# A change to a kernel

A Trainium2 kernel in Tile. Each change is traced through the code before it is run; then its result is given, and at the end why.

## The inputs

From the reference program:

~~~python
kernel_name = 'mk_cond_resid_d2_seqx_r4_6b83bc'
~~~

The reference program's inputs, by name, type and shape:

~~~text
x: float32 [16, 256, 256]
cond_8: float32 [16, 8]
L0_cond_W_up: float32 [8, 512, 256]
L0_cond_b_up: float32 [8, 512]
L0_cond_W_gate: float32 [8, 512, 256]
L0_cond_b_gate: float32 [8, 512]
L0_cond_W_down: float32 [8, 256, 512]
L0_cond_b_down: float32 [8, 256]
L1_cond_skill_gate: float32 [8, 256, 1024]
L1_cond_skill_up: float32 [8, 256, 1024]
L1_cond_skill_down: float32 [8, 1024, 256]
L1_cond_shared_gate: float32 [256, 1024]
L1_cond_shared_up: float32 [256, 1024]
L1_cond_shared_down: float32 [1024, 256]
~~~

## The kernel

This version passes the check below.

~~~python
from contextlib import ExitStack
import concourse.bass as bass
import concourse.tile as tile
from concourse import mybir
from concourse._compat import with_exitstack
F32 = mybir.dt.float32
I32 = mybir.dt.int32
AF = mybir.ActivationFunctionType
ALU = mybir.AluOpType
AX = mybir.AxisListType
FLT_MAX = 3.4028234663852886e38
B, S, D, E = 16, 256, 256, 8
H0, H1 = 512, 1024
P = 128
KD = D // P
K0 = H0 // P
K1 = H1 // P
NPR = B // 2
N2 = 2 * S
W0 = KD * H0
W1 = KD * H1
OG = W0 + 2 * K0 + KD
OD = OG + W0
F0 = OD + W0
SCALE = 1.0 / 12
SPINS = 6
@with_exitstack
def kernel_body(
    ctx: ExitStack,
    tc: tile.TileContext,
    x: bass.AP,
    cond: bass.AP,
    w0: bass.AP,
    wg: bass.AP,
    wu: bass.AP,
    wd: bass.AP,
    sg: bass.AP,
    su: bass.AP,
    sd: bass.AP,
    out: bass.AP,
):
    nc = tc.nc
    SP = mybir.EngineType.SP
    const = ctx.enter_context(tc.tile_pool(name="const", bufs=1))
    w0p = ctx.enter_context(tc.tile_pool(name="w0p", bufs=3))
    w1p = ctx.enter_context(tc.tile_pool(name="w1p", bufs=3))
    work = ctx.enter_context(tc.tile_pool(name="work", bufs=3))
    ps = ctx.enter_context(tc.tile_pool(name="ps", bufs=2, space=bass.MemoryType.PSUM))
    ctx.enter_context(tc.manual_schedule(engines={SP}))
    lg = const.tile([P, B, E], F32, name="lg")
    nc.sync.dma_start(lg.rearrange("p b e -> p (b e)"), cond.partition_broadcast(P))
    xs = [const.tile([P, KD, N2], F32, name=f"x_{pr}") for pr in range(NPR)]
    nc.sync.dma_start(xs[0], x[0])
    shared = [const.tile([P, W1], F32, name=f"{n}_sb") for n in ("sg", "su", "sd")]
    idle = const.tile([P, N2], F32, name="idle")
    nc.vector.memset(idle, 1.0)
    spin = ps.tile([P, N2], F32, tag="pg", name="spin")
    for _ in range(SPINS):
        nc.tensor.matmul(spin, lhsT=idle[:, :P], rhs=idle, start=True, stop=True)
    em8 = const.tile([P, E], F32, name="em8")
    for e in range(E):
        nc.vector.memset(em8[:, e : e + 1], float(e - E))
    em8b = em8.unsqueeze(1).to_broadcast([P, B, E])
    def over_experts(t):
        return t.unsqueeze(2).to_broadcast([P, B, E])
    def first_largest(t, k):
        m = const.tile([P, B], F32, name=f"m_{k}")
        nc.vector.tensor_reduce(m, t, AX.X, ALU.max)
        cand = const.tile([P, B, E], F32, name=f"cand_{k}")
        nc.vector.tensor_tensor(cand, t, over_experts(m), ALU.is_equal)
        nc.vector.tensor_tensor(cand, cand, em8b, ALU.mult)
        at = const.tile([P, B], F32, name=f"at_{k}")
        nc.vector.tensor_reduce(at, cand, AX.X, ALU.min)
        hot = const.tile([P, B, E], F32, name=f"hot_{k}")
        nc.vector.tensor_tensor(hot, em8b, over_experts(at), ALU.is_equal)
        idx = const.tile([P, B], I32, name=f"idx_{k}")
        nc.vector.tensor_scalar(idx, at, float(E), float(E - 1), ALU.add, ALU.min)
        return m, hot, idx
    m1, hot1, idx1 = first_largest(lg, 0)
    lg2 = const.tile([P, B, E], F32, name="lg2")
    nc.vector.tensor_scalar(lg2, hot1, -2.0, 1.0, ALU.mult, ALU.add)
    nc.vector.scalar_tensor_tensor(lg2, lg2, FLT_MAX, lg, ALU.mult, ALU.min)
    _, hot2, idx2 = first_largest(lg2, 1)
    idxs = (idx1, idx2)
    rw = const.tile([P, B, E], F32, name="rw")
    nc.vector.tensor_tensor(rw, lg, over_experts(m1), ALU.subtract)
    nc.scalar.activation(rw, rw, AF.Exp)
    tot = const.tile([P, B], F32, name="tot")
    nc.vector.tensor_reduce(tot, rw, AX.X, ALU.add)
    nc.vector.reciprocal(tot, tot)
    nc.vector.tensor_tensor(rw, rw, over_experts(tot), ALU.mult)
    wts = const.tile([P, 2, B], F32, name="wts")
    pick = const.tile([P, B, E], F32, name="pick")
    for k, hot in enumerate((hot1, hot2)):
        nc.vector.tensor_tensor(pick, rw, hot, ALU.mult)
        nc.vector.tensor_reduce(wts[:, k, :], pick, AX.X, ALU.add)
    den = const.tile([P, B], F32, name="den")
    nc.vector.tensor_tensor(den, wts[:, 0, :], wts[:, 1, :], ALU.add)
    nc.vector.reciprocal(den, den)
    wsc = const.tile([P, 2, B], F32, name="wsc")
    for k in range(2):
        nc.vector.tensor_tensor(wts[:, k, :], wts[:, k, :], den, ALU.mult)
    nc.vector.tensor_scalar(wsc, wts, SCALE, None, ALU.mult)
    nc.vector.scalar_tensor_tensor(wts, wts, 1.0 - SCALE, wsc, ALU.mult, ALU.add)
    def expert(k, b):
        return nc.values_load(
            idxs[k][0:1, b : b + 1],
            engines=[SP],
            min_val=0,
            max_val=E - 1,
            skip_runtime_bounds_check_because="the index is a minimum over -8..0 plus 8, held to at most 7",
        )
    def l0_up(b):
        pr, cols = b // 2, bass.ts(b % 2, S)
        w = w0p.tile([P, F0], F32, tag="w0", name=f"w0_{b}")
        src = w0[bass.ds(expert(0, b), 1)].rearrange("e p f -> (e p) f")
        for lo, hi in ((0, OG), (OG, OD), (OD, F0)):
            nc.sync.dma_start(w[:, lo:hi], src[:, lo:hi])
        if b % 2 == 0 and pr + 1 < NPR:
            nc.sync.dma_start(xs[pr + 1], x[pr + 1])
        if b >= B - 3:
            nc.sync.dma_start(shared[b - B + 3], (sg, su, sd)[b - B + 3])
        wup = w[:, 0:W0].rearrange("p (c h) -> p c h", c=KD)
        wgt = w[:, OG:OD].rearrange("p (c h) -> p c h", c=KD)
        bu = w[:, W0 : W0 + K0]
        bg = w[:, W0 + K0 : W0 + 2 * K0]
        hid = work.tile([P, K0, S], F32, tag="hid", name=f"hid_{b}", bufs=2)
        for hh in range(K0 // 2):
            pu = ps.tile([P, 2, S], F32, tag="pg", name=f"pu_{b}_{hh}")
            pg = ps.tile([P, 2, S], F32, tag="pu", name=f"pg_{b}_{hh}")
            for dst, wt in ((pu, wup), (pg, wgt)):
                for j in range(2):
                    for c in range(KD):
                        nc.tensor.matmul(
                            dst[:, j, :],
                            lhsT=wt[:, c, bass.ts(2 * hh + j, P)],
                            rhs=xs[pr][:, c, cols],
                            start=(c == 0),
                            stop=(c == KD - 1),
                        )
            sil = work.tile([P, 2, S], F32, tag="gel", name=f"sil_{b}_{hh}")
            for j in range(2):
                h = 2 * hh + j
                nc.scalar.activation(
                    sil[:, j, :], pu[:, j, :], AF.Silu, bias=bu[:, h : h + 1]
                )
                nc.vector.scalar_tensor_tensor(
                    hid[:, h, :], pg[:, j, :], bg[:, h : h + 1], sil[:, j, :],
                    ALU.add, ALU.mult,
                )
        return b, w, hid
    def l0_down(b, w, hid):
        pr, cols = b // 2, bass.ts(b % 2, S)
        wdn = w[:, OD:F0].rearrange("p (c d) -> p c d", c=K0)
        bd = w[:, W0 + 2 * K0 : OG]
        for c in range(KD):
            po = ps.tile([P, N2], F32, tag=f"po{c}", name=f"po0_{b}_{c}")
            for h in range(K0):
                nc.tensor.matmul(
                    po[:, :S],
                    lhsT=wdn[:, h, bass.ts(c, P)],
                    rhs=hid[:, h, :],
                    start=(h == 0),
                    stop=(h == K0 - 1),
                )
            xv = xs[pr][:, c, cols]
            nc.vector.scalar_tensor_tensor(
                xv, po[:, :S], bd[:, c : c + 1], xv, ALU.add, ALU.add
            )
    pending = None
    for b in range(B):
        now = l0_up(b)
        if pending is not None:
            l0_down(*pending)
        pending = now
    l0_down(*pending)
    def l1_weights(b, k):
        i = expert(k, b)
        ws = []
        for name, src in (("wg", wg), ("wu", wu), ("wd", wd)):
            t = w1p.tile([P, W1], F32, tag=name, name=f"{name}_{b}_{k}")
            nc.sync.dma_start(t, src[bass.ds(i, 1)].rearrange("e p f -> (e p) f"))
            ws.append(t)
        return ws
    def l1_units():
        for pr in range(NPR):
            for i in range(K1):
                yield pr, [i], None, None, shared
            for b in (2 * pr, 2 * pr + 1):
                for k in range(2):
                    ws = l1_weights(b, k)
                    for i in range(0, K1, 2):
                        yield pr, [i, i + 1], b, k, ws
    def l1_up(n, pr, chunks, b, k, ws):
        cols = bass.ds(0, N2) if b is None else bass.ts(b % 2, S)
        width = N2 if b is None else S
        pg = ps.tile([P, N2], F32, tag="pg", name=f"pg1_{n}")
        pu = ps.tile([P, N2], F32, tag="pu", name=f"pu1_{n}")
        for dst, w in ((pg, ws[0]), (pu, ws[1])):
            wt = w.rearrange("p (c h) -> p c h", c=KD)
            for j, i in enumerate(chunks):
                for c in range(KD):
                    nc.tensor.matmul(
                        dst[:, bass.ts(j, width)],
                        lhsT=wt[:, c, bass.ts(i, P)],
                        rhs=xs[pr][:, c, cols],
                        start=(c == 0),
                        stop=(c == KD - 1),
                    )
        gel = work.tile([P, N2], F32, tag="gel", name=f"gel_{n}")
        act = work.tile([P, N2], F32, tag="act", name=f"act_{n}")
        nc.scalar.activation(gel, pg, AF.Gelu_apprx_tanh)
        if b is None:
            nc.vector.tensor_tensor(act, gel, pu, ALU.mult)
        else:
            nc.vector.scalar_tensor_tensor(
                act, gel, wts[:, k, b : b + 1], pu, ALU.mult, ALU.mult
            )
        return act
    outs = {}
    def l1_down(act, pr, chunks, b, k, ws):
        wt = ws[2].rearrange("p (i d) -> p i d", i=K1)
        cols = slice(0, N2) if b is None else slice((b % 2) * S, (b % 2 + 1) * S)
        width = N2 if b is None else S
        if b is None and chunks[0] == 0:
            outs[pr] = [
                ps.tile([P, N2], F32, tag=f"po{c}", name=f"po1_{pr}_{c}")
                for c in range(KD)
            ]
        for j, i in enumerate(chunks):
            for c in range(KD):
                nc.tensor.matmul(
                    outs[pr][c][:, cols],
                    lhsT=wt[:, i, bass.ts(c, P)],
                    rhs=act[:, bass.ts(j, width)],
                    start=(b is None and i == 0),
                    stop=(b == 2 * pr + 1 and k == 1 and i == K1 - 1),
                )
        if b == 2 * pr + 1 and k == 1 and chunks[-1] == K1 - 1:
            y = work.tile([P, KD, N2], F32, tag="y", name=f"y_{pr}", bufs=2)
            for c in range(KD):
                nc.vector.tensor_tensor(y[:, c, :], outs[pr][c], xs[pr][:, c, :], ALU.add)
                nc.gpsimd.dma_start(out[pr, :, c, :], y[:, c, :])
    pending = None
    for n, unit in enumerate(l1_units()):
        act = l1_up(n, *unit)
        if pending is not None:
            l1_down(*pending)
        pending = (act, *unit)
    l1_down(*pending)
def kernel(**inputs):
    import numpy as np
    import concourse.bacc as bacc
    from concourse.bass_utils import run_bass_kernel_spmd
    a = {k: np.asarray(v) for k, v in inputs.items()}
    def rows(w):
        *lead, r, f = w.shape
        w = w.reshape(*lead, r // P, P, f)
        w = np.swapaxes(w, -3, -2)
        return np.ascontiguousarray(w).reshape(*lead, P, (r // P) * f)
    def bias(v):
        return rows(v[..., None])
    w0 = np.concatenate(
        [
            rows(np.swapaxes(a["L0_cond_W_up"], 1, 2)),
            bias(a["L0_cond_b_up"]),
            bias(a["L0_cond_b_gate"]),
            bias(a["L0_cond_b_down"]),
            rows(np.swapaxes(a["L0_cond_W_gate"], 1, 2)),
            rows(np.swapaxes(a["L0_cond_W_down"], 1, 2)),
        ],
        axis=-1,
    )
    x = a["x"].reshape(NPR, N2, KD, P).transpose(0, 3, 2, 1)
    arrays = {
        "x_dram": x,
        "cond_dram": a["cond_8"].reshape(1, B * E),
        "w0_dram": w0,
        "wg_dram": rows(a["L1_cond_skill_gate"]),
        "wu_dram": rows(a["L1_cond_skill_up"]),
        "wd_dram": rows(a["L1_cond_skill_down"]),
        "sg_dram": rows(a["L1_cond_shared_gate"]),
        "su_dram": rows(a["L1_cond_shared_up"]),
        "sd_dram": rows(a["L1_cond_shared_down"]),
    }
    arrays = {k: np.ascontiguousarray(v) for k, v in arrays.items()}
    nc = bacc.Bacc("TRN2", target_bir_lowering=False, num_devices=1)
    args = [
        nc.dram_tensor(k, v.shape, mybir.dt.from_np(v.dtype), kind="ExternalInput").ap()
        for k, v in arrays.items()
    ]
    args.append(
        nc.dram_tensor("out_dram", (NPR, P, KD, N2), F32, kind="ExternalOutput").ap()
    )
    with tile.TileContext(nc) as tc:
        kernel_body(tc, *args)
    r = run_bass_kernel_spmd(nc, [arrays], core_ids=[0])
    y = r.results[0]["out_dram"]
    return np.ascontiguousarray(y.transpose(0, 3, 2, 1)).reshape(B, S, D)
~~~

## The check

Each version is built for the chip and then run in the instruction-level simulator with its race detector on. The run must end, and the outputs must be finite and agree with the reference within bounds. A version can fail by a data race, a semaphore race, a deadlock, NaN or inf, wrong values, a read of memory that it has not written, or a refusal by the build. The simulator fills memory that was never written with NaN and refuses most reads of bytes that still belong to an earlier tile. Tile gives a tile its slot at its first write; tiles of one tag take their slots in the order in which the code first writes them, while other ready work may be reordered; a deadlock over slots is found when the kernel is built. The race detector takes semaphore waits and drains, with what follows from them, as order. Queue order serves between TensorE's matmuls and transposes, except in the row-tile case below; on another engine it does not order a compute instruction's write after an earlier compute instruction's read, whatever the distance. It also counts as data races, when nothing orders them, two engines on one PSUM bank and 32-partition quadrant, reads included; two matmuls from different row tiles of one tiling mode into one bank and quadrant; and two Pool instructions in which different Q7 cores both read or both write the same 16 partitions, the cores being counted from each operand's start partition. A wait on an engine's compute instruction covers its earlier compute instructions. Most reads of SBUF or PSUM bytes last written under another tensor's name are refused, padding included.

## Change 1, to the kernel above

~~~diff
--- before.py
+++ after.py
@@ -14,16 +14,31 @@
 P = 128
 KD = D // P
 K0 = H0 // P
-K1 = H1 // P
+KP = H1 // P // 2
 NPR = B // 2
+NA = 2 * B
+NP2 = (NA - E) // 2
 N2 = 2 * S
 W0 = KD * H0
-W1 = KD * H1
 OG = W0 + 2 * K0 + KD
-OD = OG + W0
-F0 = OD + W0
+F0 = OG + W0
 SCALE = 1.0 / 12
 SPINS = 6
+STEPS = (
+    ("X", "A11", "B11"),
+    ("Y", "A12", "B21"),
+    ("X", "S2", "T2"),
+    ("Q", "S1", "nT1"),
+    ("X", "nS3", "nT3"),
+    ("Y", "A22", "nT4"),
+    ("Q", "nS4", "B22"),
+)
+OPENS = (True, True, False, True, False, True, False)
+A_AT = {"A11": 0, "A12": 1, "A21": 2, "A22": 3}
+S_AT = {"S1": 0, "S2": 1, "nS3": 2, "nS4": 3}
+C11, C21, C12, C22 = range(4)
+B_AT = {"B11": 0, "B21": 1, "T2": 2, "B22": 3, "nT1": 4, "nT3": 5, "nT4": 6}
+UP, SINGLE_UP = 2, 8
 @with_exitstack
 def kernel_body(
     ctx: ExitStack,
@@ -31,103 +46,170 @@
     x: bass.AP,
     cond: bass.AP,
     w0: bass.AP,
-    wg: bass.AP,
-    wu: bass.AP,
+    w0d: bass.AP,
+    wq: bass.AP,
     wd: bass.AP,
-    sg: bass.AP,
-    su: bass.AP,
-    sd: bass.AP,
     out: bass.AP,
 ):
     nc = tc.nc
-    SP = mybir.EngineType.SP
+    SP, POOL = mybir.EngineType.SP, mybir.EngineType.Pool
+    ctx.enter_context(tc.manual_schedule())
     const = ctx.enter_context(tc.tile_pool(name="const", bufs=1))
-    w0p = ctx.enter_context(tc.tile_pool(name="w0p", bufs=3))
-    w1p = ctx.enter_context(tc.tile_pool(name="w1p", bufs=3))
-    work = ctx.enter_context(tc.tile_pool(name="work", bufs=3))
+    wp = ctx.enter_context(tc.tile_pool(name="wp", bufs=2))
+    work = ctx.enter_context(tc.tile_pool(name="work", bufs=2))
+    dram = ctx.enter_context(tc.tile_pool(name="dram", bufs=1, space=bass.MemoryType.DRAM))
     ps = ctx.enter_context(tc.tile_pool(name="ps", bufs=2, space=bass.MemoryType.PSUM))
-    ctx.enter_context(tc.manual_schedule(engines={SP}))
+    x1d = dram.tile([B, P, KD, S], F32, name="x1d")
+    def bank(tag, name):
+        return ps.tile([P, N2], F32, tag=tag, name=name, bufs=1 if tag in "AB" else 2)
+    def square(name):
+        return work.tile([P, NA, NA], F32, tag="c", name=name)
     lg = const.tile([P, B, E], F32, name="lg")
     nc.sync.dma_start(lg.rearrange("p b e -> p (b e)"), cond.partition_broadcast(P))
-    xs = [const.tile([P, KD, N2], F32, name=f"x_{pr}") for pr in range(NPR)]
-    nc.sync.dma_start(xs[0], x[0])
-    shared = [const.tile([P, W1], F32, name=f"{n}_sb") for n in ("sg", "su", "sd")]
-    idle = const.tile([P, N2], F32, name="idle")
+    def x_load(pr):
+        t = work.tile([P, KD, N2], F32, tag="x0", name=f"x_{pr}", bufs=3)
+        nc.sync.dma_start(t, x[pr])
+        return t
+    xs = {0: x_load(0)}
+    idle = work.tile([P, N2], F32, tag="cp", name="idle", bufs=6)
     nc.vector.memset(idle, 1.0)
-    spin = ps.tile([P, N2], F32, tag="pg", name="spin")
+    spin = bank("Y", "spin")
     for _ in range(SPINS):
         nc.tensor.matmul(spin, lhsT=idle[:, :P], rhs=idle, start=True, stop=True)
     em8 = const.tile([P, E], F32, name="em8")
     for e in range(E):
         nc.vector.memset(em8[:, e : e + 1], float(e - E))
     em8b = em8.unsqueeze(1).to_broadcast([P, B, E])
+    num = const.tile([P, NA], F32, name="num")
+    for i in range(NA):
+        nc.gpsimd.memset(num[:, i : i + 1], float(i))
     def over_experts(t):
         return t.unsqueeze(2).to_broadcast([P, B, E])
+    ats = const.tile([P, NA], F32, name="ats")
+    idx1 = const.tile([P, B], I32, name="idx1")
+    def as_index(dst, src, shift, most):
+        nc.vector.tensor_scalar(dst, src, float(shift), float(most), ALU.add, ALU.min)
     def first_largest(t, k):
         m = const.tile([P, B], F32, name=f"m_{k}")
         nc.vector.tensor_reduce(m, t, AX.X, ALU.max)
         cand = const.tile([P, B, E], F32, name=f"cand_{k}")
         nc.vector.tensor_tensor(cand, t, over_experts(m), ALU.is_equal)
         nc.vector.tensor_tensor(cand, cand, em8b, ALU.mult)
-        at = const.tile([P, B], F32, name=f"at_{k}")
+        at = ats[:, bass.ts(k, B)]
         nc.vector.tensor_reduce(at, cand, AX.X, ALU.min)
-        hot = const.tile([P, B, E], F32, name=f"hot_{k}")
-        nc.vector.tensor_tensor(hot, em8b, over_experts(at), ALU.is_equal)
-        idx = const.tile([P, B], I32, name=f"idx_{k}")
-        nc.vector.tensor_scalar(idx, at, float(E), float(E - 1), ALU.add, ALU.min)
-        return m, hot, idx
-    m1, hot1, idx1 = first_largest(lg, 0)
-    lg2 = const.tile([P, B, E], F32, name="lg2")
-    nc.vector.tensor_scalar(lg2, hot1, -2.0, 1.0, ALU.mult, ALU.add)
-    nc.vector.scalar_tensor_tensor(lg2, lg2, FLT_MAX, lg, ALU.mult, ALU.min)
-    _, hot2, idx2 = first_largest(lg2, 1)
-    idxs = (idx1, idx2)
-    rw = const.tile([P, B, E], F32, name="rw")
-    nc.vector.tensor_tensor(rw, lg, over_experts(m1), ALU.subtract)
-    nc.scalar.activation(rw, rw, AF.Exp)
-    tot = const.tile([P, B], F32, name="tot")
-    nc.vector.tensor_reduce(tot, rw, AX.X, ALU.add)
-    nc.vector.reciprocal(tot, tot)
-    nc.vector.tensor_tensor(rw, rw, over_experts(tot), ALU.mult)
-    wts = const.tile([P, 2, B], F32, name="wts")
-    pick = const.tile([P, B, E], F32, name="pick")
-    for k, hot in enumerate((hot1, hot2)):
-        nc.vector.tensor_tensor(pick, rw, hot, ALU.mult)
-        nc.vector.tensor_reduce(wts[:, k, :], pick, AX.X, ALU.add)
-    den = const.tile([P, B], F32, name="den")
-    nc.vector.tensor_tensor(den, wts[:, 0, :], wts[:, 1, :], ALU.add)
-    nc.vector.reciprocal(den, den)
-    wsc = const.tile([P, 2, B], F32, name="wsc")
-    for k in range(2):
-        nc.vector.tensor_tensor(wts[:, k, :], wts[:, k, :], den, ALU.mult)
-    nc.vector.tensor_scalar(wsc, wts, SCALE, None, ALU.mult)
-    nc.vector.scalar_tensor_tensor(wts, wts, 1.0 - SCALE, wsc, ALU.mult, ALU.add)
-    def expert(k, b):
+        return m, at
+    m1, at1 = first_largest(lg, 0)
+    as_index(idx1, at1, E, E - 1)
+    exs_i = const.tile([P, NA], I32, name="exs_i")
+    bs_i = const.tile([P, NA], I32, name="bs_i")
+    wsort = const.tile([P, NA], F32, name="wsort")
+    nwsort = const.tile([P, NA], F32, name="nwsort")
+    def choices():
+        hot = [const.tile([P, B, E], F32, name=f"hot_{k}") for k in range(2)]
+        nc.vector.tensor_tensor(hot[0], em8b, over_experts(at1), ALU.is_equal)
+        lg2 = const.tile([P, B, E], F32, name="lg2")
+        nc.vector.tensor_scalar(lg2, hot[0], -2.0, 1.0, ALU.mult, ALU.add)
+        nc.vector.scalar_tensor_tensor(lg2, lg2, FLT_MAX, lg, ALU.mult, ALU.min)
+        _, at2 = first_largest(lg2, 1)
+        nc.vector.tensor_tensor(hot[1], em8b, over_experts(at2), ALU.is_equal)
+        nc.vector.tensor_scalar(ats, ats, float(-E), -1.0, ALU.max, ALU.min)
+        rw = const.tile([P, B, E], F32, name="rw")
+        nc.vector.tensor_tensor(rw, lg, over_experts(m1), ALU.subtract)
+        nc.scalar.activation(rw, rw, AF.Exp)
+        tot = const.tile([P, B], F32, name="tot")
+        nc.vector.tensor_reduce(tot, rw, AX.X, ALU.add)
+        nc.vector.reciprocal(tot, tot)
+        nc.vector.tensor_tensor(rw, rw, over_experts(tot), ALU.mult)
+        wts = const.tile([P, 2, B], F32, name="wts")
+        for k in range(2):
+            nc.vector.tensor_tensor(hot[k], rw, hot[k], ALU.mult)
+            nc.vector.tensor_reduce(wts[:, k, :], hot[k], AX.X, ALU.add)
+        den = const.tile([P, B], F32, name="den")
+        nc.vector.tensor_tensor(den, wts[:, 0, :], wts[:, 1, :], ALU.add)
+        nc.vector.reciprocal(den, den)
+        wsc = const.tile([P, 2, B], F32, name="wsc")
+        for k in range(2):
+            nc.vector.tensor_tensor(wts[:, k, :], wts[:, k, :], den, ALU.mult)
+        nc.vector.tensor_scalar(wsc, wts, SCALE, None, ALU.mult)
+        nc.vector.scalar_tensor_tensor(wts, wts, 1.0 - SCALE, wsc, ALU.mult, ALU.add)
+        return wts.rearrange("p k b -> p (k b)")
+    def rows_of(t):
+        return t.unsqueeze(2).to_broadcast([P, NA, NA])
+    def cols_of(t):
+        return t.unsqueeze(1).to_broadcast([P, NA, NA])
+    def small(name):
+        return const.tile([P, NA], F32, name=name)
+    def order_of_work(wts):
+        tt, red = nc.vector.tensor_tensor, nc.vector.tensor_reduce
+        ab = square("ab")
+        rank, count, base, left, pos, t = map(small, ("rank", "count", "base", "left", "pos", "t"))
+        paired = small("paired")
+        tt(ab, rows_of(ats), cols_of(ats), ALU.is_equal)
+        red(count, ab, AX.X, ALU.add)
+        low = square("low")
+        tt(low, rows_of(num), cols_of(num), ALU.is_gt)
+        tt(ab, ab, low, ALU.mult)
+        red(rank, ab, AX.X, ALU.add)
+        ci = const.tile([P, NA], I32, name="ci")
+        nc.vector.tensor_copy(ci, count)
+        nc.vector.tensor_single_scalar(ci, ci, -2, ALU.bitwise_and)
+        nc.vector.tensor_copy(count, ci)
+        tt(paired, rank, count, ALU.is_lt)
+        tt(ab, rows_of(ats), cols_of(ats), ALU.is_gt)
+        tt(ab, ab, cols_of(paired), ALU.mult)
+        red(base, ab, AX.X, ALU.add)
+        tt(base, base, rank, ALU.add)
+        nc.vector.tensor_scalar(left, paired, -1.0, 1.0, ALU.mult, ALU.add)
+        tt(low, low, cols_of(left), ALU.mult)
+        red(t, low, AX.X, ALU.add)
+        n_paired = const.tile([P, 1], F32, name="n_paired")
+        red(n_paired, paired, AX.X, ALU.add)
+        nc.vector.tensor_scalar(t, t, n_paired, None, ALU.add)
+        tt(base, base, t, ALU.subtract)
+        tt(base, base, paired, ALU.mult)
+        tt(pos, base, t, ALU.add)
+        at = square("at")
+        tt(at, rows_of(num), cols_of(pos), ALU.is_equal)
+        def sorted_(dst, v):
+            got = square("got")
+            tt(got, at, v, ALU.mult)
+            red(dst, got, AX.X, ALU.add)
+        sorted_(t, cols_of(ats))
+        as_index(exs_i, t, E, E - 1)
+        nb = num[:, :B].unsqueeze(1).unsqueeze(1).to_broadcast([P, NA, 2, B])
+        got = square("got")
+        tt(got.rearrange("p s (k b) -> p s k b", k=2), at.rearrange("p s (k b) -> p s k b", k=2), nb, ALU.mult)
+        red(t, got, AX.X, ALU.add)
+        as_index(bs_i, t, 0, B - 1)
+        sorted_(wsort, cols_of(wts))
+        nc.vector.tensor_scalar(nwsort, wsort, -1.0, None, ALU.mult)
+    def held(t, i, most, engine=SP):
         return nc.values_load(
-            idxs[k][0:1, b : b + 1],
-            engines=[SP],
+            t[0:1, i : i + 1],
+            engines=[engine],
             min_val=0,
-            max_val=E - 1,
-            skip_runtime_bounds_check_because="the index is a minimum over -8..0 plus 8, held to at most 7",
+            max_val=most,
+            skip_runtime_bounds_check_because="held between 0 and the largest index when it is made",
         )
-    def l0_up(b):
+    def l0_load(b):
+        e = held(idx1, b, E - 1)
+        w = work.tile([P, F0], F32, tag="c", name=f"w0_{b}")
+        src = w0[bass.ds(e, 1)].rearrange("e p f -> (e p) f")
+        for lo, hi in ((0, OG), (OG, F0)):
+            nc.sync.dma_start(w[:, lo:hi], src[:, lo:hi])
+        wdn = wp.tile([P, W0], F32, tag="d", name=f"w0d_{b}")
+        nc.sync.dma_start(wdn, w0d[bass.ds(e, 1)].rearrange("e p f -> (e p) f"))
+        return w, wdn
+    def l0_up(b, w):
         pr, cols = b // 2, bass.ts(b % 2, S)
-        w = w0p.tile([P, F0], F32, tag="w0", name=f"w0_{b}")
-        src = w0[bass.ds(expert(0, b), 1)].rearrange("e p f -> (e p) f")
-        for lo, hi in ((0, OG), (OG, OD), (OD, F0)):
-            nc.sync.dma_start(w[:, lo:hi], src[:, lo:hi])
-        if b % 2 == 0 and pr + 1 < NPR:
-            nc.sync.dma_start(xs[pr + 1], x[pr + 1])
-        if b >= B - 3:
-            nc.sync.dma_start(shared[b - B + 3], (sg, su, sd)[b - B + 3])
         wup = w[:, 0:W0].rearrange("p (c h) -> p c h", c=KD)
-        wgt = w[:, OG:OD].rearrange("p (c h) -> p c h", c=KD)
+        wgt = w[:, OG:F0].rearrange("p (c h) -> p c h", c=KD)
         bu = w[:, W0 : W0 + K0]
         bg = w[:, W0 + K0 : W0 + 2 * K0]
-        hid = work.tile([P, K0, S], F32, tag="hid", name=f"hid_{b}", bufs=2)
+        hid = work.tile([P, K0, S], F32, tag="bt", name=f"hid_{b}", bufs=7)
         for hh in range(K0 // 2):
-            pu = ps.tile([P, 2, S], F32, tag="pg", name=f"pu_{b}_{hh}")
-            pg = ps.tile([P, 2, S], F32, tag="pu", name=f"pg_{b}_{hh}")
+            pu = bank("X", f"pu_{b}_{hh}").rearrange("p (j s) -> p j s", j=2)
+            pg = bank("Q", f"pg_{b}_{hh}").rearrange("p (j s) -> p j s", j=2)
             for dst, wt in ((pu, wup), (pg, wgt)):
                 for j in range(2):
                     for c in range(KD):
@@ -138,7 +220,7 @@
                             start=(c == 0),
                             stop=(c == KD - 1),
                         )
-            sil = work.tile([P, 2, S], F32, tag="gel", name=f"sil_{b}_{hh}")
+            sil = work.tile([P, 2, S], F32, tag="cp", name=f"sil_{b}_{hh}", bufs=6)
             for j in range(2):
                 h = 2 * hh + j
                 nc.scalar.activation(
@@ -148,13 +230,13 @@
                     hid[:, h, :], pg[:, j, :], bg[:, h : h + 1], sil[:, j, :],
                     ALU.add, ALU.mult,
                 )
-        return b, w, hid
-    def l0_down(b, w, hid):
+        return hid
+    def l0_down(b, w, wdn, hid):
         pr, cols = b // 2, bass.ts(b % 2, S)
-        wdn = w[:, OD:F0].rearrange("p (c d) -> p c d", c=K0)
+        wdn = wdn.rearrange("p (c d) -> p c d", c=K0)
         bd = w[:, W0 + 2 * K0 : OG]
         for c in range(KD):
-            po = ps.tile([P, N2], F32, tag=f"po{c}", name=f"po0_{b}_{c}")
+            po = bank("AB"[c], f"po0_{b}_{c}")
             for h in range(K0):
                 nc.tensor.matmul(
                     po[:, :S],
@@ -167,87 +249,297 @@
             nc.vector.scalar_tensor_tensor(
                 xv, po[:, :S], bd[:, c : c + 1], xv, ALU.add, ALU.add
             )
+        nc.gpsimd.dma_start(x1d[b], xs[pr][:, :, cols])
+        nc.gpsimd.dma_start(out[b], xs[pr][:, :, cols])
+    class Unit:
+        def __init__(self, n, experts=None, batches=None, at=None):
+            self.n, self.at = n, at
+            self.fixed_expert, self.fixed_batches = experts, batches
+            self.width = 1 if at is not None and at >= 2 * NP2 else 2
+            self.q, self.s = {}, {}
+        def expert(self):
+            if self.fixed_expert is not None:
+                return self.fixed_expert
+            if not hasattr(self, "e"):
+                self.e = held(exs_i, self.at, E - 1)
+            return self.e
+        def batch(self, t, engine=SP):
+            if self.fixed_batches is not None:
+                return self.fixed_batches[t]
+            return held(bs_i, self.at + t, B - 1, engine)
+        def weight(self, t, sign=1):
+            if self.at is None:
+                return None
+            v = wsort if sign > 0 else nwsort
+            return v[:, self.at + t : self.at + t + 1]
+        def load_q(self, j):
+            t = wp.tile([P, 2, 4, P], F32, tag="q", name=f"q_{self.n}_{j}", bufs=6)
+            src = wq[bass.ds(self.expert(), 1), j].rearrange("e p f -> (e p) f")
+            nc.sync.dma_start(t.rearrange("p m k h -> p (m k h)"), src)
+            self.q[j] = t
+        def load_d(self):
+            t = wp.tile([P, 4, KP, P], F32, tag="d", name=f"d_{self.n}")
+            src = wd[bass.ds(self.expert(), 1)].rearrange("e p f -> (e p) f")
+            nc.sync.dma_start(t.rearrange("p k j h -> p (k j h)"), src)
+            self.d = t
+        def load_x(self):
+            t = work.tile([P, 7, S], F32, tag="xt", name=f"xt_{self.n}")
+            for i in range(self.width):
+                src = x1d[bass.ds(self.batch(i), 1)].rearrange("b p c s -> (b p) c s")
+                nc.sync.dma_start(t[:, 2 * i : 2 * i + 2, :], src)
+            self.xt = t
+        def sums_x(self):
+            if self.width == 2:
+                self.sums_b(self.xt)
+                self.x = {n: self.xt[:, i, :] for n, i in B_AT.items()}
+        @staticmethod
+        def sums_b(t):
+            tt = nc.vector.tensor_tensor
+            tt(t[:, 4:6, :], t[:, 0:3:2, :], t[:, 2:4, :], ALU.subtract)
+            tt(t[:, 2, :], t[:, C22, :], t[:, 4, :], ALU.add)
+            tt(t[:, 6, :], t[:, C21, :], t[:, 2, :], ALU.subtract)
+        @staticmethod
+        def sums_a(a, s):
+            tt = nc.gpsimd.tensor_tensor
+            tt(s("S1"), a("A21"), a("A22"), ALU.add)
+            tt(s("S2"), s("S1"), a("A11"), ALU.subtract)
+            tt(s("nS3"), a("A21"), a("A11"), ALU.subtract)
+            tt(s("nS4"), s("S2"), a("A12"), ALU.subtract)
+        def sums_q(self, j):
+            if self.width == 2:
+                s = wp.tile([P, 2, 4, P], F32, tag="s", name=f"s_{self.n}_{j}", bufs=5)
+                q = self.q[j]
+                self.sums_a(lambda n: q[:, :, A_AT[n], :], lambda n: s[:, :, S_AT[n], :])
+                self.s[j] = s
+        def sums_d(self):
+            if self.width == 2:
+                s = wp.tile([P, 4, KP, P], F32, tag="ds", name=f"ds_{self.n}")
+                d = self.d
+                self.sums_a(lambda n: d[:, A_AT[n]], lambda n: s[:, S_AT[n]])
+                self.ds = s
+        def add_out(self, ys):
+            first = None
+            for t in range(self.width):
+                dst = out[bass.ds(self.batch(t, POOL), 1)].rearrange("b p c s -> (b p) c s")
+                ins = nc.gpsimd.dma_start(dst, ys[:, :, t, :], accum_op=ALU.add)
+                first = first or ins
+    class Pair(Unit):
+        def start(self):
+            self.banks, self.copies, self.c, self.acts = {}, {}, {}, []
+        def copy(self, j, n):
+            t = work.tile([P, N2], F32, tag="cp", name=f"{n}_{self.n}_{j}", bufs=6)
+            nc.scalar.activation(t, self.banks["X", j], AF.Copy)
+            self.copies[n, j] = t
+        def combine(self, j, block, n, tag, op):
+            nc.vector.tensor_tensor(
+                self.c[j][:, block].rearrange("p m s -> p (m s)"),
+                self.copies[n, j], self.banks[tag, j], op,
+            )
+        def up(self, j, k):
+            tag, a, b = STEPS[k]
+            if k == 0:
+                self.c[j] = work.tile([P, 4, 2, S], F32, tag="c", name=f"c_{self.n}_{j}")
+            if OPENS[k]:
+                self.banks[tag, j] = bank(tag, f"{tag}_{self.n}_{j}_{k}")
+            for m in range(2):
+                nc.tensor.matmul(
+                    self.banks[tag, j][:, bass.ts(m, S)],
+                    lhsT=self.q[j][:, m, A_AT[a], :] if a in A_AT else self.s[j][:, m, S_AT[a], :],
+                    rhs=self.x[b],
+                    start=OPENS[k] and m == 0,
+                    stop=True,
+                    skip_group_check=True,
+                )
+            if k == 0:
+                self.copy(j, "u1")
+            elif k == 1:
+                self.combine(j, C11, "u1", "Y", ALU.add)
+            elif k == 2:
+                self.copy(j, "u2")
+            elif k == 4:
+                self.copy(j, "u3")
+                self.combine(j, C22, "u3", "Q", ALU.subtract)
+            elif k == 5:
+                self.combine(j, C21, "u3", "Y", ALU.add)
+            elif k == 6:
+                self.combine(j, C12, "u2", "Q", ALU.subtract)
+        def act(self, j):
+            c = self.c[j]
+            nc.scalar.activation(c[:, :, 0, :], c[:, :, 0, :], AF.Gelu_apprx_tanh)
+            t = work.tile([P, 7, S], F32, tag="bt", name=f"bt_{self.n}_{j}", bufs=7)
+            nc.vector.tensor_tensor(t[:, 0:4, :], c[:, :, 0, :], c[:, :, 1, :], ALU.mult)
+            self.acts.append(t)
+        def act_sums(self, j):
+            self.sums_b(self.acts[j])
+        def down(self, k):
+            tag, a, b = STEPS[k]
+            if k == 0:
+                self.ys = work.tile([P, KD, 2, S], F32, tag="ys", name=f"ys_{self.n}")
+            if OPENS[k]:
+                self.banks[tag] = bank({"X": "A", "Q": "B", "Y": "Y"}[tag], f"d{tag}_{self.n}_{k}")
+            src = self.d[:, A_AT[a]] if a in A_AT else self.ds[:, S_AT[a]]
+            d = self.banks[tag][:, :S]
+            for j in range(KP):
+                nc.tensor.matmul(
+                    d,
+                    lhsT=src[:, j, :],
+                    rhs=self.acts[j][:, B_AT[b], :],
+                    start=OPENS[k] and j == 0,
+                    stop=j == KP - 1,
+                    skip_group_check=True,
+                )
+            def early(block):
+                t = work.tile([P, S], F32, tag="dz", name=f"dz_{self.n}_{block}", bufs=4)
+                w = self.weight(block // 2)
+                nc.scalar.activation(t, self.banks["X"][:, :S], AF.Copy, scale=1.0 if w is None else w)
+                self.copies[block] = t
+            def late(block, tag, sign):
+                t, src = self.copies[block], self.banks[tag][:, :S]
+                dst = self.ys[:, block % 2, block // 2, :]
+                w = self.weight(block // 2, sign)
+                if w is None:
+                    nc.vector.tensor_tensor(dst, t, src, ALU.add if sign > 0 else ALU.subtract)
+                else:
+                    nc.vector.scalar_tensor_tensor(dst, src, w, t, ALU.mult, ALU.add)
+            if k == 0:
+                early(C11)
+            elif k == 1:
+                late(C11, "Y", 1)
+            elif k == 2:
+                early(C12)
+            elif k == 4:
+                early(C22)
+                early(C21)
+                late(C22, "Q", -1)
+            elif k == 5:
+                late(C21, "Y", 1)
+            elif k == 6:
+                late(C12, "Q", -1)
+                self.add_out(self.ys)
+        def run(self, line):
+            self.start()
+            for j in range(KP):
+                line.quarter()
+                line.main(UP, lambda j=j: self.up(j, 0))
+                line.main(UP, lambda j=j: self.up(j, 1))
+                for k in (2, 3, 4, 5):
+                    line.main(UP, lambda j=j, k=k: self.up(j, k))
+                line.later(2 * UP, lambda j=j: self.up(j, 6))
+                line.later(3 * UP, lambda j=j: self.act(j))
+                line.later(6 * UP, lambda j=j: self.act_sums(j))
+            for k in range(7):
+                line.later(18 + 6 * k, lambda k=k: self.down(k))
+            line.later(18 + 6 * 7, lambda: None)
+    class Single(Unit):
+        def up(self, j):
+            pg, pu = bank("X", f"pg_{self.n}_{j}"), bank("Q", f"pu_{self.n}_{j}")
+            for m, dst in enumerate((pg, pu)):
+                for half in range(2):
+                    for c in range(KD):
+                        nc.tensor.matmul(
+                            dst[:, bass.ts(half, S)],
+                            lhsT=self.q[j][:, m, 2 * half + c, :],
+                            rhs=self.xt[:, c, :],
+                            start=(c == 0),
+                            stop=(c == KD - 1),
+                        )
+            gel = work.tile([P, N2], F32, tag="cp", name=f"gel_{self.n}_{j}", bufs=6)
+            act = work.tile([P, N2], F32, tag="cp", name=f"act_{self.n}_{j}", bufs=6)
+            nc.scalar.activation(gel, pg, AF.Gelu_apprx_tanh)
+            nc.vector.tensor_tensor(act, gel, pu, ALU.mult)
+            self.acts.append(act)
+        def down(self, j):
+            if j == 0:
+                self.po = bank("Y", f"po_{self.n}")
+            for half in range(2):
+                for c in range(KD):
+                    nc.tensor.matmul(
+                        self.po[:, bass.ts(c, S)],
+                        lhsT=self.d[:, 2 * c + half, j, :],
+                        rhs=self.acts[j][:, bass.ts(half, S)],
+                        start=(j == 0 and half == 0 and c == 0),
+                        stop=(j == KP - 1 and half == 1),
+                        skip_group_check=True,
+                    )
+            if j == KP - 1:
+                ys = work.tile([P, KD, 1, S], F32, tag="ys", name=f"ys_{self.n}")
+                nc.scalar.activation(
+                    ys.rearrange("p c t s -> p (c t s)"), self.po, AF.Copy, scale=self.weight(0)
+                )
+                self.add_out(ys)
+        def run(self, line):
+            self.acts = []
+            for j in range(KP):
+                line.quarter()
+                line.main(SINGLE_UP, lambda j=j: self.up(j))
+                line.later(SINGLE_UP, lambda j=j: self.down(j))
+            line.later(SINGLE_UP, lambda: None)
+    units = [Pair(0, E, (0, 1))]
+    units += [Pair(1 + i, at=2 * i) for i in range(NP2)]
+    units += [Single(1 + NP2 + i, at=2 * NP2 + i) for i in range(NA - 2 * NP2)]
+    units += [Pair(len(units) + i, E, (2 * i, 2 * i + 1)) for i in range(1, NPR)]
+    quarters = [(u, j) for u in units for j in range(KP)]
+    Q_AHEAD, S_AHEAD = 5, 3
+    class Line:
+        def __init__(self):
+            self.clock, self.waiting, self.at = 0, [], -1
+        def main(self, time, f):
+            f()
+            self.clock += time
+            self.flush(self.clock)
+        def later(self, after, f):
+            self.waiting.append((self.clock + after, len(self.waiting), f))
+        def flush(self, until):
+            while True:
+                due = [w for w in self.waiting if w[0] <= until]
+                if not due:
+                    return
+                first = min(due, key=lambda w: w[0])
+                self.waiting.remove(first)
+                first[2]()
+        def quarter(self):
+            self.at += 1
+            n, j = divmod(self.at, KP)
+            if self.at + Q_AHEAD < len(quarters):
+                u, i = quarters[self.at + Q_AHEAD]
+                u.load_q(i)
+            if self.at + S_AHEAD < len(quarters):
+                u, i = quarters[self.at + S_AHEAD]
+                u.sums_q(i)
+            if n + 1 < len(units):
+                if j == 1:
+                    units[n + 1].load_x()
+                if j == 3:
+                    units[n + 1].sums_x()
+            if j == 0 and n:
+                units[n].load_d()
+            if j == 2:
+                units[n].sums_d()
     pending = None
     for b in range(B):
-        now = l0_up(b)
+        w, wdn = l0_load(b)
+        if b % 2 == 0 and b // 2 + 1 < NPR:
+            xs[b // 2 + 1] = x_load(b // 2 + 1)
+        hid = l0_up(b, w)
         if pending is not None:
             l0_down(*pending)
-        pending = now
+        pending = (b, w, wdn, hid)
+        if b == 0:
+            wts = choices()
+        if 8 <= b < 8 + Q_AHEAD:
+            units[0].load_q(b - 8) if b < 12 else units[1].load_q(b - 12)
+        if 10 <= b < 10 + S_AHEAD:
+            units[0].sums_q(b - 10)
+        if b == 13:
+            units[0].load_x()
+            units[0].sums_x()
+    order_of_work(wts)
     l0_down(*pending)
-    def l1_weights(b, k):
-        i = expert(k, b)
-        ws = []
-        for name, src in (("wg", wg), ("wu", wu), ("wd", wd)):
-            t = w1p.tile([P, W1], F32, tag=name, name=f"{name}_{b}_{k}")
-            nc.sync.dma_start(t, src[bass.ds(i, 1)].rearrange("e p f -> (e p) f"))
-            ws.append(t)
-        return ws
-    def l1_units():
-        for pr in range(NPR):
-            for i in range(K1):
-                yield pr, [i], None, None, shared
-            for b in (2 * pr, 2 * pr + 1):
-                for k in range(2):
-                    ws = l1_weights(b, k)
-                    for i in range(0, K1, 2):
-                        yield pr, [i, i + 1], b, k, ws
-    def l1_up(n, pr, chunks, b, k, ws):
-        cols = bass.ds(0, N2) if b is None else bass.ts(b % 2, S)
-        width = N2 if b is None else S
-        pg = ps.tile([P, N2], F32, tag="pg", name=f"pg1_{n}")
-        pu = ps.tile([P, N2], F32, tag="pu", name=f"pu1_{n}")
-        for dst, w in ((pg, ws[0]), (pu, ws[1])):
-            wt = w.rearrange("p (c h) -> p c h", c=KD)
-            for j, i in enumerate(chunks):
-                for c in range(KD):
-                    nc.tensor.matmul(
-                        dst[:, bass.ts(j, width)],
-                        lhsT=wt[:, c, bass.ts(i, P)],
-                        rhs=xs[pr][:, c, cols],
-                        start=(c == 0),
-                        stop=(c == KD - 1),
-                    )
-        gel = work.tile([P, N2], F32, tag="gel", name=f"gel_{n}")
-        act = work.tile([P, N2], F32, tag="act", name=f"act_{n}")
-        nc.scalar.activation(gel, pg, AF.Gelu_apprx_tanh)
-        if b is None:
-            nc.vector.tensor_tensor(act, gel, pu, ALU.mult)
-        else:
-            nc.vector.scalar_tensor_tensor(
-                act, gel, wts[:, k, b : b + 1], pu, ALU.mult, ALU.mult
-            )
-        return act
-    outs = {}
-    def l1_down(act, pr, chunks, b, k, ws):
-        wt = ws[2].rearrange("p (i d) -> p i d", i=K1)
-        cols = slice(0, N2) if b is None else slice((b % 2) * S, (b % 2 + 1) * S)
-        width = N2 if b is None else S
-        if b is None and chunks[0] == 0:
-            outs[pr] = [
-                ps.tile([P, N2], F32, tag=f"po{c}", name=f"po1_{pr}_{c}")
-                for c in range(KD)
-            ]
-        for j, i in enumerate(chunks):
-            for c in range(KD):
-                nc.tensor.matmul(
-                    outs[pr][c][:, cols],
-                    lhsT=wt[:, i, bass.ts(c, P)],
-                    rhs=act[:, bass.ts(j, width)],
-                    start=(b is None and i == 0),
-                    stop=(b == 2 * pr + 1 and k == 1 and i == K1 - 1),
-                )
-        if b == 2 * pr + 1 and k == 1 and chunks[-1] == K1 - 1:
-            y = work.tile([P, KD, N2], F32, tag="y", name=f"y_{pr}", bufs=2)
-            for c in range(KD):
-                nc.vector.tensor_tensor(y[:, c, :], outs[pr][c], xs[pr][:, c, :], ALU.add)
-                nc.gpsimd.dma_start(out[pr, :, c, :], y[:, c, :])
-    pending = None
-    for n, unit in enumerate(l1_units()):
-        act = l1_up(n, *unit)
-        if pending is not None:
-            l1_down(*pending)
-        pending = (act, *unit)
-    l1_down(*pending)
+    units[0].load_d()
+    line = Line()
+    for u in units:
+        u.run(line)
+    line.flush(1 << 30)
 def kernel(**inputs):
     import numpy as np
     import concourse.bacc as bacc
@@ -260,6 +552,8 @@
         return np.ascontiguousarray(w).reshape(*lead, P, (r // P) * f)
     def bias(v):
         return rows(v[..., None])
+    def with_shared(w, s):
+        return np.concatenate([a[w], a[s][None]], axis=0)
     w0 = np.concatenate(
         [
             rows(np.swapaxes(a["L0_cond_W_up"], 1, 2)),
@@ -267,21 +561,26 @@
             bias(a["L0_cond_b_gate"]),
             bias(a["L0_cond_b_down"]),
             rows(np.swapaxes(a["L0_cond_W_gate"], 1, 2)),
-            rows(np.swapaxes(a["L0_cond_W_down"], 1, 2)),
         ],
         axis=-1,
     )
+    wq = np.stack(
+        [
+            with_shared("L1_cond_skill_gate", "L1_cond_shared_gate"),
+            with_shared("L1_cond_skill_up", "L1_cond_shared_up"),
+        ]
+    ).reshape(2, E + 1, KD, P, 2, KP, P)
+    wq = wq.transpose(1, 5, 3, 0, 4, 2, 6).reshape(E + 1, KP, P, 2 * 4 * P)
+    wd = with_shared("L1_cond_skill_down", "L1_cond_shared_down").reshape(E + 1, 2, KP, P, KD, P)
+    wd = wd.transpose(0, 3, 4, 1, 2, 5).reshape(E + 1, P, 4 * KP * P)
     x = a["x"].reshape(NPR, N2, KD, P).transpose(0, 3, 2, 1)
     arrays = {
         "x_dram": x,
         "cond_dram": a["cond_8"].reshape(1, B * E),
         "w0_dram": w0,
-        "wg_dram": rows(a["L1_cond_skill_gate"]),
-        "wu_dram": rows(a["L1_cond_skill_up"]),
-        "wd_dram": rows(a["L1_cond_skill_down"]),
-        "sg_dram": rows(a["L1_cond_shared_gate"]),
-        "su_dram": rows(a["L1_cond_shared_up"]),
-        "sd_dram": rows(a["L1_cond_shared_down"]),
+        "w0d_dram": rows(np.swapaxes(a["L0_cond_W_down"], 1, 2)),
+        "wq_dram": wq,
+        "wd_dram": wd,
     }
     arrays = {k: np.ascontiguousarray(v) for k, v in arrays.items()}
     nc = bacc.Bacc("TRN2", target_bir_lowering=False, num_devices=1)
@@ -289,9 +588,7 @@
         nc.dram_tensor(k, v.shape, mybir.dt.from_np(v.dtype), kind="ExternalInput").ap()
         for k, v in arrays.items()
     ]
-    args.append(
-        nc.dram_tensor("out_dram", (NPR, P, KD, N2), F32, kind="ExternalOutput").ap()
-    )
+    args.append(nc.dram_tensor("out_dram", (B, P, KD, S), F32, kind="ExternalOutput").ap())
     with tile.TileContext(nc) as tc:
         kernel_body(tc, *args)
     r = run_bass_kernel_spmd(nc, [arrays], core_ids=[0])
~~~

### Trace

1. The diff, in order.
 - Constants: KP=4, NA=32, NP2=12, N2=512, W0=1024, OG=1034, F0=2058. STEPS/OPENS give a seven-product scheme.
 - Pools: `wp` (tags q, s, d, ds), `work` (bufs=2; tags c, x0, cp, bt, xt, ys, dz), a DRAM pool with `x1d`, and PSUM tags X, Y, Q (2 each) and A, B (1 each). `manual_schedule()` loses `engines={SP}`.
 - Routing: `choices()` and `order_of_work()`, the latter with [P,32,32] squares in tag c.
 - Layer 0: w0 goes to tag c, w0d to tag d, hid to bt, sil to cp. Results go to `x1d[b]` and `out[b]`.
 - Layer 1: Pair and Single units, accumulating DMAs into `out`, and a Line that orders the issue.
 - Host: new layouts for wq, wd and out.

2. Space. `wp`: q 6×4096=24576, s 5×4096=20480, d 2×8192=16384, ds 2×8192=16384, which is 77824 B. `work`: c 2×8232≈16.5 KB, x0 3×4096=12288, cp 6×2048=12288, bt 7×7168=50176, xt 14336, ys 8192, dz 4096, about 117.8 KB. Const: seven 512-byte tiles plus small ones, about 6 KB. The sum is about 202 thousand bytes, against roughly 208 KiB (212992) usable. It fits by more than 5 KiB. PSUM: 2+2+2+1+1=8 banks, exactly full.

3. PSUM accumulation in `Pair.up`. X opens at k=0 with `start=OPENS[k] and m == 0`, so the bank's bits are cleared. m=0 writes columns 0..255, then m=1 writes columns 256..511 with clear bits and overwrites. k=2 and k=4 add onto X. Q opens at 3 and adds at 6. Y opens at 1 and again at 5 with a new tile. The Trainium skill's PSUM page states that `first_mm` clears the whole bank and that a later matmul overwrites where the bit is clear. Closed.

4. Algebra. `sums_b`: slots 4,5 = slots (0,2) − slots (2,3). On load, slots 0..3 hold B11, B21, B12, B22. So nT1 = B11−B12, nT3 = B12−B22, then T2 = B22+nT1 and nT4 = B21−T2. Slot 2 (B12) is overwritten only after slot 5 was made. C11 = A11B11+A12B21 is right. X after k=2 is A11B11+S2T2. Q at k=3 is S1·nT1, and C12 = u2 − (S1·nT1 + nS4·B22) = u2 + S1T1 + S4B22, the Winograd form. C22 = u3 − Q likewise. Signs close.

5. Legality on Pool. `sums_a` uses SBUF operands only, each core on its own partitions. No PSUM operand reaches Pool. Closed.

6. Tag c in layer 0, two slots. Trip b=0: w0_0 takes slot 0. b=1: w0_1 takes slot 1. b=2: w0_2 needs w0_0 released. Its last reader is `l0_down(0)`, through `bd = w[:, W0 + 2 * K0 : OG]`, issued on trip 1. Closed. Trip 15: w0_15 takes the slot of w0_13, whose `l0_down(13)` was issued on trip 14. The trip then issues `l0_down(14)` and sets `pending = (b, w, wdn, hid)` for b=15.

7. What holds tag c after the loop? w0_14 is released once `l0_down(14)` completes. w0_15 is still live: `l0_down(15)` reads columns 1032..1033 as `bd[:, c : c + 1]` in a Vector `scalar_tensor_tensor`. The order of the code is
 `order_of_work(wts)`
 `l0_down(*pending)`
so w0_15's last reader is written after all of `order_of_work`.

8. First writes in `order_of_work`. `ab = square("ab")`, then `tt(ab, rows_of(ats), cols_of(ats), ALU.is_equal)` takes w0_14's slot. `red(count, ab, ...)` reads it. Next `low = square("low")` and `tt(low, rows_of(num), cols_of(num), ALU.is_gt)` need a second slot. Could `ab` be free by then? No: `tt(ab, ab, low, ALU.mult)` follows and reads both. So three tiles of tag c (w0_15, ab, low) must be live, and `square` passes no `bufs`, leaving the pool's 2.

9. Can `l0_down(15)` run first? Its matmuls need hid_15, wdn and banks A/B, all independent of the sort. Its release of w0_15, though, needs its Vector `scalar_tensor_tensor`. The `low` write is also on Vector (`tt` is `nc.vector.tensor_tensor`) and stands earlier. With the scheduler free to reorder, the Vector read could pass the blocked write. The change replaces `manual_schedule(engines={SP})` by `manual_schedule()`. The engine set was the restriction, so its removal reads as fixing every engine to the written order. Vector then stops at `low`, which waits for w0_15, which waits for a later Vector instruction: a cycle. The body of `manual_schedule` is not printed; this reading rests on the argument dropped.

10. Does another view avoid it, for instance `bd` copied elsewhere? `l0_down` takes `bd` straight from `w`, and `w` is the `tag="c"` tile from `l0_load`. No copy exists. The cycle stands.

11. Remaining slots. x0 has 3: x_3 is loaded at b=4, after `l0_down(1)` on trip 2. Closed. bt has 7: with clock 0 at a later Pair's start, its act(0), act(1), act(2) fall at 18, 30, 42 while the former four tiles are live, 7 in all. act(3) falls at 54; the former unit's down(6) was queued for 18+36=54 and earlier in the list, so `min` picks it first. Closed. q: 5 ahead plus the current one equals 6. At each `quarter()` the previous quarter's up(j,6) is due at clock +4, so up to two quarters may still be unread. At quarter a, tile a+5 needs tile a−1's slot, whose last reader up(a−1, 6) is issued later; but this wait sits on SP, and TensorE reaches that reader without needing tile a+5. Only later SP work is held, so no cycle by itself. s: 3 ahead, plus current and previous, equals 5. Closed.

12. DRAM order. `out[b]` is first stored on Pool in `l0_down`, then accumulated. The skill says an accumulate must wait for the earlier DMA's semaphore. Both accesses name `out`, the dynamic one over the whole range, so Tile's tracking of accesses is what must order them. The unused `first` in `add_out` does not affect this. No fault is shown here.

13. Weighing. The arithmetic and PSUM bits hold up. The tag c cycle depends on no data and on no timing, only on Vector keeping written order, and the build meets it while assigning slots, before any simulation. The forecast is a deadlock at `low` in `order_of_work`. The residual doubt is the unprinted default of `manual_schedule()`.

Verdict before the run: it deadlocks (chance of passing: 7 in 100).

### Result

The version deadlocked.

~~~text
DeadlockException: Deadlock detected!
Tile low_1066 (needed by I-1067, InstTensorTensor from kernel.py::150) is waiting for a slot of tag 'c' of pool 'work' (bufs=2); all of that tag's slots are held by ab_1056, w0_15_1006.
Tile Y_0_1_1_1173 (needed by I-1174, InstMatmult from kernel.py::345) is waiting for a slot of tag 'Y' of pool 'ps' (bufs=2); all of that tag's slots are held by Y_0_0_1_1131, Y_0_0_5_1147.
If the tiles on a line above must be live at the same time, raise bufs= for their tag or give some of them another tag.
  line 592, in kernel: with tile.TileContext(nc) as tc:
~~~

## Trying a fix

Steps 8 and 9 found it: Vector stops at `low_1066`, both `c` slots held by `ab_1056` and `w0_15_1006`; the `Y` line follows, its combines queued behind. Also, trip 12's `units[1].load_q` reads `exs_i` before `order_of_work` writes it. Sorting earlier, outside `c`, cures both.

~~~diff
--- before.py
+++ after.py
@@ -64,5 +64,5 @@
         return ps.tile([P, N2], F32, tag=tag, name=name, bufs=1 if tag in "AB" else 2)
     def square(name):
-        return work.tile([P, NA, NA], F32, tag="c", name=name)
+        return work.tile([P, NA, NA], F32, tag="ys", name=name)
     lg = const.tile([P, B, E], F32, name="lg")
     nc.sync.dma_start(lg.rearrange("p b e -> p (b e)"), cond.partition_broadcast(P))
@@ -527,4 +527,6 @@
         if b == 0:
             wts = choices()
+        if b == 8:
+            order_of_work(wts)
         if 8 <= b < 8 + Q_AHEAD:
             units[0].load_q(b - 8) if b < 12 else units[1].load_q(b - 12)
@@ -534,5 +536,4 @@
             units[0].load_x()
             units[0].sums_x()
-    order_of_work(wts)
     l0_down(*pending)
     units[0].load_d()
~~~

Tag `ys` is idle until unit 0's down products, has two slots of 4096 bytes, and a square is 4096 bytes; never more than two squares are live, so no space is added. Running on trip 8 puts the writes of `exs_i` before the read on trip 12. The main risk is a later fault in layer 1, such as the accumulating stores or the many loaded indices, which the deadlock kept from running. Chance of passing: 77 in 100.

The patched version passed the check.

The run confirms that the patched version builds and agrees with the reference; it was not run on a chip. The patch cures the deadlock for the check. The new tag and the earlier call were run only together, so the early read of `exs_i` has no run of its own. No part of the change is given up: the sort moves, so that Vector now does it before trip 9's work, and its squares change tag. By the code the move alone would not cure the deadlock, since `w0_8` is still pending at that call and would hold a slot of `c` beside `ab` and `low`.

## Why change 1 failed

The rule comes from the build: a tile's first write waits until a slot of its tag is free, and an engine that keeps the written order cannot reach a later release. Before the change the layer 0 weights had `tag="w0"` to themselves and routing used `const` tiles.

The second rule, from the check, is that memory must be written before it is read. The kernel above made `idx1` and `idx2` before any load used them.

On a chip. The build stops while the instructions are being ordered, so no program exists and nothing reaches a chip.

The trace in hindsight. The forecast was right. Steps 7 to 9 decided it. Step 9 rested on a guess about the unprinted `manual_schedule()`; the message bears it out, and with it answers step 13's residual doubt.

The trace missed the early read of `exs_i` on trip 12, which no run showed by itself. Step 11 is wrong about tag `q`: `up(a−1, 6)` takes `nS4` from `self.s`, so the last TensorE reader of a Pair's `q` tile is `up(j, 5)`, issued before the next `quarter()`. Its finding of no cycle there stands. The second waiting tile, `Y_0_1_1`, was not foreseen either.

To carry over. When scratch tiles borrow a tag from a loop's buffers and one engine keeps the written order, count, at each scratch tile's first write, the slots still held by the loop's pending tiles and by earlier scratch tiles. When a routine that writes indices is called after a loop, look for prefetches inside the loop that already read them.
